# A change to a kernel

A Trainium2 kernel in raw Bass. Each change is traced through the code before it is run; then its result is given, and at the end why.

## The inputs

From the reference program:

~~~python
kernel_name = 'mk_seq_postln_d1_jaxref_r8_0adee2'
~~~

The reference program's inputs, by name, type and shape:

~~~text
L0_attn_x: float32 [4, 1024, 128]
L0_attn_Wq: float32 [128, 128]
L0_attn_Wk: float32 [128, 128]
L0_attn_Wv: float32 [128, 128]
L0_attn_Wo: float32 [128, 128]
L0_attn_Wg1: float32 [128, 8]
L0_attn_Wg2: float32 [8, 128]
L0_attn_ln_w: float32 [128]
L0_attn_ln_b: float32 [128]
L0_ffn_gate_w: float32 [128, 8]
L0_ffn_Wg: float32 [8, 128, 352]
L0_ffn_Wu: float32 [8, 128, 352]
L0_ffn_Wd: float32 [8, 352, 128]
L0_ffn_Sg: float32 [128, 176]
L0_ffn_Su: float32 [128, 176]
L0_ffn_Sd: float32 [176, 128]
~~~

## The kernel

This version passes the check below. Parts that the changes do not touch are left out, as marked.

~~~python
import math
from contextlib import ExitStack
import numpy as np
import concourse.bass as bass
from concourse import mybir
TOKENS, CH, HEADS, HD = 4096, 128, 16, 8
P = 128
H = P // 2
TILES = TOKENS // P
SEQ = 1024
BATCH_TILES = SEQ // P
EPS = 1e-5
U = 4
EXPERTS, TOP, INNER, SHARED = 8, 2, 352, 176
IC = 3
SC = 2
SLOTS = 2 * P
REGION = TOKENS + SLOTS
SLOT_TILES = (TOP * TOKENS + EXPERTS * (SLOTS - 1)) // SLOTS
DUMMY = SLOT_TILES - TOP * TOKENS // SLOTS
ROW = 132
DEST, WEIGHT = 128, 129
R = 4
QUADS = TILES // R
XR, KR, TR, VR, GR, SR, MR, HR = 4, 4, 3, 5, 3, 3, 8, 3
LAST_STEP = TILES + 5
SPLIT_FROM = 10
FINALS, FT = 8, TILES // 8
SUMS_ON_DVE = 4
FINALS_ON_DVE = (6,)
YROWS = TOP * TOKENS + (EXPERTS + DUMMY) * SLOTS
FAR_BELOW = -3.0e38
def constants():
    f = np.float32
    d = HD
    inv = (f(1.0) / np.power(f(10000.0), np.arange(0, d, 2, dtype=f) / f(d))).astype(f)
    ang = (np.arange(SEQ, dtype=f)[:, None] * inv[None, :]).astype(f).astype(np.float64)
    cos = np.concatenate([np.cos(ang), np.cos(ang)], -1)
    sin = np.concatenate([-np.sin(ang), np.sin(ang)], -1)
    tab = lambda a: np.tile(a.reshape(BATCH_TILES, P, d).transpose(1, 0, 2), (1, TOKENS // SEQ, 1)).reshape(P, TILES * d)
    row = np.arange(P)
    tri = (row[:, None] % H) <= np.arange(H)[None, :]
    own = (row[:, None] // HD) == (row[None, :] // HD)
    center = 0.5 * (np.eye(P) - 1.0 / P)
    parts = {"cos": tab(cos), "sin": tab(sin), "tri": tri, "own": own, "center": center, "identity": np.eye(P),
             "spread": (row[:, None] % 32) // HD == np.arange(4)[None, :],
             "countdown": np.tile(EXPERTS - np.arange(EXPERTS)[None, :], (P, 1)),
             "first": np.tile(np.arange(EXPERTS)[None, :] * REGION, (P, 1)),
             "row": np.arange(P)[:, None],
             "small": np.tile(np.array([[CH * EPS, EPS, -0.5]]), (P, 1))}
# ... lines 51 to 54 left out
def index_constants():
    p = np.arange(P)[:, None, None]
    pairs = (np.arange(TOP)[None, None, :] * TOKENS + np.arange(TILES)[None, :, None] + p * TILES).reshape(P, -1)
    return pairs.astype(np.int32)
def pad_rows():
    rows = np.zeros(((EXPERTS + DUMMY) * SLOTS, ROW), np.int32)
    rows[:, DEST] = TOP * TOKENS + np.arange(len(rows))
    return rows.view(np.float32)
def half_constants():
    r = np.arange(P)
    first = np.where(r[:, None] == 0, np.arange(EXPERTS)[None, :] * REGION, 0)
    return np.concatenate([r[:, None] < r[None, :], np.ones((P, P)), first], 1).astype(np.float16)
_, CONST_AT = constants()
CONST_W = sum(w for _, w in CONST_AT.values())
def build(nc, x, xT, Wqkv, Wg1T, Wg2, Wo, ln, gate_w, Wg, Wu, Wd, Sgu, Sd, consts, halves, indices, pads, out):
    f32, f16, i32, u32 = mybir.dt.float32, mybir.dt.float16, mybir.dt.int32, mybir.dt.uint32
    ALU, ACT, AX = mybir.AluOpType, mybir.ActivationFunctionType, mybir.AxisListType
    ctx = ExitStack()
    with ctx:
        sb = lambda n, s, d=f32: ctx.enter_context(nc.sbuf_tensor(n, s, d))
        ps = lambda n, s, d=f32: ctx.enter_context(nc.psum_tensor(n, s, d))
        sem = lambda n: ctx.enter_context(nc.semaphore(n))
        const_sb = sb("const_sb", [P, CONST_W])
        C = lambda k: const_sb[:, CONST_AT[k][0]:CONST_AT[k][0] + CONST_AT[k][1]]
# ... lines 79 to 82 left out
        w_gate = sb("w_gate", [P, P])
        g1T = sb("g1T", [HD, P])
        g2 = sb("g2", [HD, P])
        ln_w_b = sb("ln_w_b", [P, 2])
        wo = sb("wo", [P, P])
# ... lines 88 to 128 left out
        picked_places = sb("picked_places", [P, TOP, R, EXPERTS])
        place = sb("place", [P, QUADS, TOP, R], u32)
        ends = sb("ends", [P, EXPERTS], i32)
        pair_counts = sb("pair_counts", [P, EXPERTS])
# ... lines 133 to 142 left out
        FFN_LOADS = 16 * (3 + 2 + IC)
# ... lines 144 to 154 left out
        arena = ffn_staged[:, :, :, :].rearrange("p e g n -> p (e g n)")
        n = 0
        silu_gate = arena[:, n:n + 2 * IC * SLOTS].rearrange("p (a c n) -> p a c n", a=2, c=IC)
        n += 2 * IC * SLOTS
        hidden_T = arena[:, n:n + HR * IC * SLOTS].rearrange("p (a c n) -> p a c n", a=HR, c=IC)
        n += HR * IC * SLOTS
        scaled_y = arena[:, n:n + U * 2 * P].rearrange("p (a b n) -> p a b n", a=U, b=2)
        slots_T = sb("slots_T", [P, U, 2, SLOTS], f16)
        slot_meta = sb("slot_meta", [P, MR, 2, 2])
        shared_hidden_T = masked_energies[:, :, :, :].rearrange("p a b n -> p a (b n)").rearrange("p a (c n) -> p a c n", c=SC)
        shared_silu_T = v_spread[:, 0:4, :, :, :].rearrange("p a c i n -> p (a c i n)").rearrange("p (a c n) -> p a c n", a=2, c=SC)
        x1_flat = x1_rows[:, :, :, :].rearrange("p t c n -> p (t c n)")
        y0 = x1_flat[:, 0:TILES * P].rearrange("p (t c) -> p t c", c=P)
        y1 = x1_flat[:, TILES * P:2 * TILES * P].rearrange("p (t c) -> p t c", c=P)
        final_parts = sb("final_parts", [P, TILES, 6])
        final_mean_var = sb("final_mean_var", [P, TILES, 2])
        final_var = sb("final_var", [P, TILES])
        final_inverse = sb("final_inverse", [P, TILES])
        final_shift = sb("final_shift", [P, TILES])
        rows = nc.dram_tensor("rows", [(EXPERTS + 1) * REGION, ROW], f32).ap()
        row_halves = rows.bitcast(f16)
        ydram = nc.dram_tensor("ydram", [YROWS, P], f32).ap()
        b_in = ps("b_in", [P, 512])
        b_turn = ps("b_turn", [P, 512])
        b_es = ps("b_es", [P, 4, 512])
        b_o = ps("b_o", [P, 512])
        b_p = ps("b_p", [P, 512])
        products_ps = b_es[:, 3, 256:512]
        outT = b_o[:, 0:P]
        cos_ps = b_o[:, P:P + BATCH_TILES * HD]
        gate_ps = b_turn[:, 2 * P:3 * P]
        projected_out = b_p[:, 0:2 * P]
        x1T_ps = b_p[:, 2 * P:3 * P]
        logits_ps = b_p[:, 3 * P:3 * P + R * EXPERTS]
        rank_ps = b_p[:, 3 * P + R * EXPERTS:3 * P + 2 * R * EXPERTS]
        ends_ps = b_p[:, 3 * P + 2 * R * EXPERTS:3 * P + (2 * R + 1) * EXPERTS]
        n = P + BATCH_TILES * HD
        countdown_ps = b_o[:, n:n + EXPERTS]
        quad_logits = b_o[:, n + EXPERTS:n + (1 + R) * EXPERTS]
        shared_up_banks = [b_es[:, n, :] for n in range(4)]
        shared_y = [b_turn[:, :], b_in[:, :]]
        y_ps = [b_p[:, 0:SLOTS], b_in[:, 0:SLOTS]]
        sum_banks = [None] * SUMS_ON_DVE + [b_in[:, :], b_es[:, 3, :], b_turn[:, :], b_o[:, :]]
        up_banks = [(b_es[:, 0, :], b_es[:, 1, :], b_es[:, 2, :]), (b_es[:, 3, :], b_turn[:, :], b_o[:, :])]
        weights_loaded = sem("weights_loaded")
        x_loaded = sem("x_loaded")
        indices_loaded = sem("indices_loaded")
        ffn_loaded = sem("ffn_loaded")
        warm_zeroed = sem("warm_zeroed")
        setup_act = sem("setup_act")
        setup_products = sem("setup_products")
        setup_dve = sem("setup_dve")
        setup_pool = sem("setup_pool")
        shared_w_padded = sem("shared_w_padded")
        weights_padded = sem("weights_padded")
        weights_hi_done = sem("weights_hi_done")
        weights_lo_done = sem("weights_lo_done")
        projected = sem("projected")
        qk_silu_done = sem("qk_silu_done")
        v_done = sem("v_done")
        cos_done = sem("cos_done")
        sin_done = sem("sin_done")
        roped_done = sem("roped_done")
        turned = sem("turned")
        turns_copied = sem("turns_copied")
        gate_tanh_done = sem("gate_tanh_done")
        products_done = sem("products_done")
        products_masked = sem("products_masked")
        state_added = sem("state_added")
        attended = sem("attended")
        gated = sem("gated")
        bank_p_written = sem("bank_p_written")
        squares_summed = sem("squares_summed")
        var_eps_done = sem("var_eps_done")
        powers_done = sem("powers_done")
# ... lines 230 to 259 left out
        shared_y_done = sem("shared_y_done")
        shared_added = sem("shared_added")
        hidden_done = sem("hidden_done")
        expert_y_done = sem("expert_y_done")
        results_summed = sem("results_summed")
        first_added = sem("first_added")
        second_added = sem("second_added")
        final_stats = sem("final_stats")
        final_moments = sem("final_moments")
        final_var_eps = sem("final_var_eps")
        final_recip = sem("final_recip")
        final_rstd = sem("final_rstd")
        normalised = sem("normalised")
        normalised_by_dve = sem("normalised_by_dve")
        out_stored = sem("out_stored")
        xT_loaded = [sem(f"xT_loaded{k}") for k in range(XR)]
        expert_up_done = [sem(f"expert_up_done{c}") for c in range(IC)]
        expert_silu_done = [sem(f"expert_silu_done{c}") for c in range(IC)]
        energies_done = sem("energies_done")
        masked = [sem(f"masked{r}") for r in range(2)]
        slots_loaded = [sem(f"slots_loaded{k}") for k in range(U)]
        meta_loaded = [sem(f"meta_loaded{k}") for k in range(MR)]
        rows_scattered = [sem(f"rows_scattered{k}") for k in range(R)]
        yscaled = [sem(f"yscaled{k}") for k in range(U)]
        y_scattered = [sem(f"y_scattered{k}") for k in range(U)]
        results_loaded = [sem(f"results_loaded{k}") for k in range(FINALS)]
        block = ctx.enter_context(nc.Block())
        up_at = {TILES: 0, TILES + 1: 1, TILES + 3: 2, TILES + 5: 3}
        down_at = {TILES + 2: 0, TILES + 4: 1}
        UPS_IN_STEPS, DOWNS_IN_STEPS = len(up_at), len(down_at)
        def tile(t):
            return 0 <= t < TILES
        def quad_routed(s):
            t = s - 5
            return t // R if tile(t) and t % R == R - 1 else None
        def rank_step(g):
            return R * g + R - 1 + 5 + (3 if g < QUADS - 2 else QUADS - g)
        def quad_ranked(s):
            return next((g for g in range(QUADS) if rank_step(g) == s), None)
        def summed(q, n):
            return x_sb[:, FT * q + n, :] if q < SUMS_ON_DVE else sum_banks[q][:, n * P:(n + 1) * P]
        def slot_steps(body, n, after):
            for step in range(n + after):
                body(step // U, step % U)
        def exists(t, n=SLOT_TILES):
            return 0 <= t < n
        def stage(i, j, lag):
            k = j + lag
            return exists(U * i + k), U * i + k, k % U, i + k // U
        @block.sync
        def _(sp):
            sp.dma_start(w_raw[:, :], Wqkv).then_inc(weights_loaded, 16)
            sp.dma_start(const_sb[:, :], consts).then_inc(weights_loaded, 16)
            for k in range(XR):
                sp.dma_start(xT_ring[:, k, :], xT[:, k * P:(k + 1) * P]).then_inc(xT_loaded[k], 16)
            sp.dma_start(wo[:, :], Wo).then_inc(weights_loaded, 16)
            sp.dma_start(ln_w_b[:, :], ln).then_inc(weights_loaded, 16)
            sp.dma_start(destinations[:, :], indices).then_inc(indices_loaded, 16)
            for b in range(4):
                sp.dma_start(x_sb[:, 8 * b:8 * b + 8, :], x[SEQ * b:SEQ * (b + 1), :].rearrange("(t p) c -> p t c", p=P)).then_inc(x_loaded, 16)
            sp.dma_start(rows[EXPERTS * REGION:EXPERTS * REGION + DUMMY * SLOTS, :], pads[EXPERTS * SLOTS:, :]).then_inc(dummy_rows_stored, 16)
            w_down_chunks = w_down[:, :, :].rearrange("p e (c h) -> p e c h", c=IC)
            def load_ffn(part):
                if part == 0:
                    sp.dma_start(shared_staged[:, :, :], Sgu).then_inc(ffn_loaded, 16)
                    sp.dma_start(ffn_staged[:, :, 0, :], Wg.rearrange("e h i -> h e i")).then_inc(ffn_loaded, 16)
                if part == 1:
                    sp.dma_start(ffn_staged[:, :, 1, :], Wu.rearrange("e h i -> h e i")).then_inc(ffn_loaded, 16)
                    sp.dma_start(shared_w_down[:, 0, :], Sd[0:P, :]).then_inc(ffn_loaded, 16)
                    sp.wait_ge(shared_w_padded, 1)
                    sp.dma_start(shared_w_down[0:SHARED - P, 1, :], Sd[P:SHARED, :]).then_inc(ffn_loaded, 16)
                if part == 2:
                    for c in range(IC):
                        n = min(P, INNER - c * P)
                        sp.dma_start(w_down_chunks[0:n, :, c, :], Wd[:, c * P:c * P + n, :].rearrange("e i h -> i e h")).then_inc(ffn_loaded, 16)
            def turn_rows(t):
                if not tile(t):
                    return
                sp.wait_ge(x1T_lo_done, t + 1)
                sp.dma_start_transpose(x1_halves[:, t, 0, 0:2 * P].rearrange("p (a n) -> p a n", a=2), x1T[:, t, :, :].rearrange("p a n -> p (a n)")).then_inc(rows_turned[t % R], 16)
            def double_rows(g):
                for k in range(R):
                    sp.wait_ge(rows_turned[k], 16 * (g + 1))
                quad = x1_halves[:, R * g:R * g + R, :, 0:2 * P]
                sp.dma_start(quad[:, :, 1, :], quad[:, :, 0, :]).then_inc(rows_doubled[g % 2], 16)
            def rows_out(t):
                if tile(t - 1) and t % R == 0:
                    double_rows(t // R - 1)
                turn_rows(t)
# ... lines 349 to 363 left out
            for k in range(R):
                sp.wait_ge(rows_scattered[k], 32 * QUADS)
            sp.wait_ge(fill_rows_stored, 16 * EXPERTS)
            sp.wait_ge(dummy_rows_stored, 16)
            sp.wait_ge(weights_hi_done, 1 + EXPERTS); sp.wait_ge(weights_lo_done, 1 + EXPERTS)
            def load(i, j):
                t = U * i + j
                at = sp.value_load(tile_list[0:1, bass.ds(2 * t, 1)], min_val=0, max_val=EXPERTS * REGION + (DUMMY - 1) * SLOTS)
                at = sp.snap(at)
                if exists(t - U):
                    sp.wait_ge(expert_up_done[IC - 1], t - U + 1)
                    sp.wait_ge(table_loaded, 16)
                sp.dma_start_transpose(slots_T[:, j, :, :], row_halves[bass.ds(at, SLOTS), 0:2 * P]).then_inc(slots_loaded[j], 16)
                if exists(t - MR):
                    sp.wait_ge(y_scattered[j], 32 * (i - MR // U + 1))
                    sp.wait_ge(table_loaded, 16)
                sp.dma_start(slot_meta[:, t % MR, :, :], rows[bass.ds(at, SLOTS), DEST:DEST + 2].rearrange("(b p) w -> p b w", p=P)).then_inc(meta_loaded[t % MR], 16)
# ... lines 381 to 390 left out
            for q in range(FINALS):
                on_dve = sum(p <= q for p in FINALS_ON_DVE)
                if q in FINALS_ON_DVE:
                    sp.wait_ge(normalised_by_dve, FT * on_dve)
                else:
                    sp.wait_ge(normalised, FT * (q + 1 - on_dve))
                sp.dma_start(out[q * FT * P:(q + 1) * FT * P, :].rearrange("(t p) c -> p t c", p=P), x_sb[:, FT * q:FT * q + FT, :]).then_inc(out_stored, 16)
# ... lines 398 to 401 left out
        def _(pe):
            pe.wait_ge(weights_loaded, 128)
            def proj(t):
                if not tile(t):
                    return
                pe.wait_ge(xT_loaded[t % XR], 16 * (t // XR + 1))
                if tile(t - 1):
                    pe.wait_ge(v_done, t)
                x_t = xT_ring[:, t % XR, :]
                nc.tensor.matmul(b_in[:, 0:3 * P], x_t, w_raw[:, :], start=True, stop=True).then_inc(projected, 1)
            def turn(t):
                if not tile(t):
                    return
                pe.wait_ge(roped_done, t + 1)
                if tile(t - 1):
                    pe.wait_ge(turns_copied, t); pe.wait_ge(gate_tanh_done, t)
                nc.tensor.matmul(gate_ps, w_gate[:, :], xT_ring[:, t % XR, :], start=True, stop=True)
                nc.tensor.transpose(b_turn[:, 0:P], roped[:, t % KR, P:2 * P], C("identity"))
                nc.tensor.transpose(b_turn[:, P:2 * P], roped[:, t % KR, 0:P], C("identity")).then_inc(turned, 1)
# ... lines 421 to 434 left out
            def products_of(t):
                if not tile(t):
                    return
                pe.wait_ge(v_done, t + 1)
                if tile(t - 1):
                    pe.wait_ge(products_masked, t)
                k = t % KR
                nc.tensor.matmul(products_ps, roped[:, k, P:2 * P], v_rows[:, k, :, :].rearrange("p a n -> p (a n)"), start=True, stop=True).then_inc(products_done, 1)
            def attend(t):
# ... lines 444 to 447 left out
                if tile(t - 1):
                    pe.wait_ge(gated, t)
                first = t % BATCH_TILES == 0
                qT = turns[:, t % TR, 5 * P:6 * P]
                if not first:
                    pe.wait_ge(state_added, t - t // BATCH_TILES)
                    nc.tensor.matmul(outT, states[:, t % SR, :], qT, start=True, stop=False, skip_group_check=True)
                nc.tensor.matmul(outT[:, H:P], products[:, t % 2, 1, :], qT[:, H:P], start=first, stop=False, skip_group_check=True)
# ... lines 456 to 462 left out
            def bank_p(s):
                routed = quad_routed(s - 1)
                if not (tile(s - 2) or tile(s - 5) or quad_ranked(s) is not None):
                    return
                if tile(s - 3):
                    pe.wait_ge(x_summed, s - 2)
                if tile(s - 5):
                    pe.wait_ge(x1T_hi_done, s - 4); pe.wait_ge(x1T_lo_done, s - 4)
                if routed is not None:
                    pe.wait_ge(logits_read, routed + 1)
                if quad_ranked(s - 1) is not None:
                    pe.wait_ge(rank_read, quad_ranked(s - 1) + 1)
                last = None
# ... lines 476 to 484 left out
                ranked = quad_ranked(s)
                if ranked is not None:
                    pe.wait_ge(choice_marked, ranked + 1)
                    if ranked:
# ... lines 489 to 496 left out
                    last = nc.tensor.matmul(ranks, all_ones, earlier_marks, start=False, stop=True, skip_group_check=True)
                    if ranked == QUADS - 1:
                        for t in range(R + 1):
                            nc.tensor.matmul(ends_ps, all_ones, chosen[:, ranked % 2, t, :], start=(t == 0), stop=False)
# ... lines 501 to 508 left out
            def shared_up(q):
# ... lines 510 to 514 left out
                for c in range(SC):
                    if q:
                        pe.wait_ge(shared_hidden_done, 2 * q - 1 + c)
                    for gu in range(2):
# ... lines 519 to 522 left out
                        nc.tensor.matmul(bank, w, xl, start=False, stop=False)
                        nc.tensor.matmul(bank, wlo, xh, start=False, stop=True).then_inc(shared_up_done if gu else shared_gate_done, 1)
            def shared_down(q):
                k = q % 2
# ... lines 527 to 541 left out
            nc.tensor.matmul(b_p[:, P:2 * P], g1T[:, :], g2[:, :], start=True, stop=True)
            nc.tensor.matmul(b_p[:, 2 * P:3 * P], ln_b_cols[:, :], wo[:, :], start=True, stop=True).then_inc(setup_products, 1)
            proj(1)
            pe.wait_ge(setup_act, 4)
# ... lines 546 to 562 left out
            def expert_of(t):
                return pe.value_load(tile_list[0:1, bass.ds(2 * t + 1, 1)], min_val=0, max_val=EXPERTS - 1)
# ... lines 565 to 594 left out
            shared_down(QUADS - 1)
            pe.wait_ge(shared_added, QUADS)
            pe.wait_ge(weights_hi_done, 1 + EXPERTS); pe.wait_ge(weights_lo_done, 1 + EXPERTS)
            pe.wait_ge(rank_read, QUADS)
            def experts(i, j):
                t = U * i + j
                if exists(t):
                    if t:
                        owner[j] = expert_of(t)
                    up(i, j, owner[j])
                down(i, j, -2, owner[j - 2])
            slot_steps(experts, SLOT_TILES, 2)
            def group(a, q):
                return a[:, FT * q:FT * q + FT, :].rearrange("p t c -> p (t c)")
# ... lines 609 to 617 left out
        def _(act):
# ... lines 619 to 626 left out
            def silu_qk(t):
                act.wait_ge(projected, t + 1)
                if tile(t - KR):
                    act.wait_ge(cos_done, t - KR + 1); act.wait_ge(sin_done, t - KR + 1)
                nc.scalar.activation(qk[:, t % KR, :], b_in[:, 0:2 * P], ACT.Silu).then_inc(qk_silu_done, 1)
# ... lines 632 to 644 left out
            def queries_copy(t):
                if not tile(t):
                    return
                act.wait_ge(turned, t + 1)
                if tile(t - TR):
                    act.wait_ge(attended, t - TR + 1)
                for j in range(4):
                    nc.scalar.activation(turns[:, t % TR, j * P:(j + 1) * P], b_turn[:, P:2 * P], ACT.Copy, scale=C("spread")[:, j:j + 1])
            def keys_copy(t):
                if not tile(t):
                    return
                nc.scalar.activation(turns[:, t % TR, 4 * P:6 * P], b_turn[:, 0:2 * P], ACT.Copy).then_inc(turns_copied, 1)
                if tile(t - GR):
                    act.wait_ge(gated, t - GR + 1)
                nc.scalar.activation(gate_tanh[:, t % GR, :], gate_ps, ACT.Tanh, scale=0.5).then_inc(gate_tanh_done, 1)
            def x1T_hi(t):
                if not tile(t):
                    return
                nc.scalar.activation(x1T[:, t, 0, :], x1T_ps, ACT.Copy).then_inc(x1T_hi_done, 1)
            def squares(t):
                if not tile(t):
                    return
                if tile(t - 1):
                    act.wait_ge(squares_summed, t)
                if tile(t - 2):
                    act.wait_ge(var_eps_done, t - 1)
                nc.scalar.activation(squares_out[:, :], projected_out[:, 0:P], ACT.Square, accum_out=stat[:, t % 2, 0:1]).then_inc(squares_summed, 1)
            def normalise(t):
                if not tile(t):
                    return
                act.wait_ge(x1_shift_done, t + 1)
                nc.scalar.activation(x_sb[:, t, :], x_plus[:, t % 2, :], ACT.Identity, scale=rstd[:, 1 - t % 2, 1:2], bias=x1_shift[:, t % 2:t % 2 + 1]).then_inc(x1_done, 1)
            def weigh(g):
                act.wait_ge(gap_done, g + 1)
                nc.scalar.activation(gap_tanh[:, :], gap[:, g % 2, :], ACT.Tanh, scale=0.5).then_inc(gap_tanh_done, 1)
                act.wait_ge(gap_tanh_done, g + 1)
                for c in range(TOP):
                    ins = nc.scalar.activation(x1_rows[:, R * g:R * g + R, c, WEIGHT:WEIGHT + 1], gap_tanh[:, :].unsqueeze(2), ACT.Copy,
                                               scale=(0.5, -0.5)[c], bias=0.5)
                ins.then_inc(weighed, 1)
            def split(e):
                if e < 0:
                    act.wait_ge(ffn_loaded, FFN_LOADS)
                    nc.scalar.activation(shared_hi[:, :, 0:SHARED], shared_staged[:, :, :], ACT.Copy).then_inc(weights_hi_done, 1)
                else:
                    nc.scalar.activation(w_hi[:, e, :, 0:INNER], ffn_staged[:, e, :, :], ACT.Copy).then_inc(weights_hi_done, 1)
            def shared(q):
                for c in range(SC):
                    act.wait_ge(shared_gate_done, 2 * q + c + 1)
                    if q >= 2:
                        act.wait_ge(shared_hidden_done, 2 * (q - 2) + c + 1)
                    elif q == 0 and c == 0:
                        act.wait_ge(attended, TILES)
                    nc.scalar.activation(shared_silu_T[:, q % 2, c, :], shared_up_banks[c], ACT.Silu).then_inc(shared_silu_done, 1)
            act.wait_ge(setup_pool, 4)
            silu_qk(0); v_copy(0)
            act.wait_ge(setup_products, 1)
            nc.scalar.activation(w_gate[:, :], b_p[:, P:2 * P], ACT.Copy).then_inc(setup_act, 1)
            nc.scalar.activation(rhs2[:, P:], b_p[:, 0:P], ACT.Copy, scale=math.sqrt(CH)).then_inc(setup_act, 1)
            nc.scalar.activation(bias_row[:, :], b_p[:, 2 * P:3 * P], ACT.Copy).then_inc(setup_act, 1)
            silu_qk(1); v_copy(1)
            queries_copy(0)
            silu_qk(2); v_copy(2)
            for s in range(LAST_STEP + 1):
# ... lines 709 to 718 left out
                if quad_ranked(s) is not None:
                    weigh(quad_ranked(s))
                if s >= SPLIT_FROM and (s - SPLIT_FROM) % 2 == 0 and (s - SPLIT_FROM) // 2 <= EXPERTS:
                    split((s - SPLIT_FROM) // 2 - 1)
                if s in up_at:
                    shared(up_at[s])
            for q in range(UPS_IN_STEPS, QUADS):
                shared(q)
            def silu(i, j, c):
                t = U * i + j
                if exists(t - 2) and c == 0:
                    act.wait_ge(hidden_done, t - 1)
                act.wait_ge(expert_up_done[c], t + 1)
                nc.scalar.activation(silu_gate[:, j % 2, c, :], up_banks[j % 2][c][:, 0:SLOTS], ACT.Silu).then_inc(expert_silu_done[c], 1)
            def scale(i, j, lag):
                ok, t, k, r = stage(i, j, lag)
                if not ok:
                    return
                act.wait_ge(expert_y_done, t + 1); act.wait_ge(meta_loaded[t % MR], 16 * (t // MR + 1))
                if exists(t - U):
                    act.wait_ge(y_scattered[k], 32 * r)
                for b in range(2):
                    ins = nc.scalar.activation(scaled_y[:, k, b, :], y_ps[k % 2][:, b * P:(b + 1) * P], ACT.Copy, scale=slot_meta[:, t % MR, b, 1:2])
                ins.then_inc(yscaled[k], 1)
            def experts(i, j):
                if exists(U * i + j):
                    for c in range(IC):
                        silu(i, j, c)
                scale(i, j, -2)
# ... lines 748 to 757 left out
        def _(dve):
# ... lines 759 to 762 left out
            nc.vector.tensor_scalar(ln_b_cols[:, :], ones[:, :], ln_w_b[:, 1:2], None, ALU.mult).then_inc(setup_dve, 1)
            def rope_cos(t):
                if not tile(t):
                    return
                dve.wait_ge(qk_silu_done, t + 1)
                cos = cos_ps[:, t % BATCH_TILES * HD:(t % BATCH_TILES + 1) * HD].unsqueeze(1).broadcast_to([P, 2 * HEADS, HD])
                nc.vector.tensor_tensor(roped[:, t % KR, :].rearrange("p (h d) -> p h d", d=HD),
                                        qk[:, t % KR, :].rearrange("p (h d) -> p h d", d=HD), cos, ALU.mult).then_inc(cos_done, 1)
            def rope_add(t):
                if not tile(t):
                    return
                dve.wait_ge(cos_done, t + 1); dve.wait_ge(sin_done, t + 1)
                nc.vector.tensor_tensor(roped[:, t % KR, :], roped[:, t % KR, :], turned_qk[:, t % 2, :], ALU.add).then_inc(roped_done, 1)
            def mask(t, r):
                if not tile(t):
                    return
                dve.wait_ge(products_done if r else energies_done, t + 1)
                if tile(t - 2) and r == 0:
                    dve.wait_ge(attended, t - 1)
                tri = C("tri").unsqueeze(1).unsqueeze(1).broadcast_to([P, 2, 4, H])
                nc.vector.tensor_tensor(masked_energies[:, t % 2, 2 * r:2 * r + 2, :].rearrange("p c (b n) -> p c b n", n=H),
                                        b_es[:, 2 * r:2 * r + 2, 0:256].rearrange("p c (b n) -> p c b n", n=H), tri, ALU.mult).then_inc(masked[r], 1)
            def mask_products(t):
                if not tile(t):
                    return
                if tile(t - 2):
                    dve.wait_ge(state_added, t - 1 - (t - 1) // BATCH_TILES)
                nc.vector.tensor_tensor(products[:, t % 2, :, :], products_ps.rearrange("p (a n) -> p a n", a=2),
                                        C("own").unsqueeze(1).broadcast_to([P, 2, P]), ALU.mult).then_inc(products_masked, 1)
            def gate(t):
                if not tile(t):
                    return
                dve.wait_ge(attended, t + 1)
                if t == 0:
                    dve.wait_ge(gate_tanh_done, 1)
                nc.vector.scalar_tensor_tensor(out=gated_out[:, t % 2, :], in0=gate_tanh[:, t % GR, :], scalar=1.0, in1=outT,
                                               op0=ALU.add, op1=ALU.mult).then_inc(gated, 1)
            def add_x(t):
                if not tile(t):
                    return
                if t == 0:
                    dve.wait_ge(x_biased, 1)
                dve.wait_ge(powers_done, t + 1)
                nc.vector.scalar_tensor_tensor(out=x_plus[:, t % 2, :], in0=projected_out[:, P:2 * P], scalar=rstd[:, t % 2, 0:1], in1=x_sb[:, t, :],
                                               op0=ALU.mult, op1=ALU.add).then_inc(x_summed, 1)
            def x1_shifted(t):
                if not tile(t):
                    return
                if not tile(t + 1):
                    dve.wait_ge(powers_done, t + 2)
                dve.wait_ge(x1_moments, t + 1)
                nc.vector.tensor_scalar(x1_shift[:, t % 2:t % 2 + 1], stat[:, 1 - t % 2, 1:2], rstd[:, 1 - t % 2, 1:2], -1.0,
                                        ALU.mult, ALU.mult).then_inc(x1_shift_done, 1)
            def x_stats(t):
                if not tile(t):
                    return
                dve.wait_ge(x_summed, t + 1)
                nc.vector.bn_stats(moment_parts[:, t % 2, :], x_plus[:, t % 2, :]).then_inc(x1_stats, 1)
            def x_moments(t):
                if not tile(t):
                    return
                dve.wait_ge(x1_stats, t + 1)
                nc.vector.bn_aggr(stat[:, 1 - t % 2, 1:3], moment_parts[:, t % 2, :]).then_inc(x1_moments, 1)
            def x1T_lo(t):
                if not tile(t):
                    return
                dve.wait_ge(x1T_hi_done, t + 1)
                nc.vector.tensor_tensor(x1T[:, t, 1, :], x1T_ps, x1T[:, t, 0, :], ALU.subtract).then_inc(x1T_lo_done, 1)
            link = [0]
            def route(ins):
                link[0] += 1
                ins.then_inc(route_step, 1)
            def last_routed():
                dve.wait_ge(route_step, link[0])
            wide = lambda a: a.unsqueeze(2).broadcast_to([P, R, EXPERTS])
            countdown = countdown_ps.unsqueeze(1).broadcast_to([P, R, EXPERTS])
            logits = quad_logits.rearrange("p (t e) -> p t e", e=EXPERTS)
            def take_logits(g):
                dve.wait_ge(bank_p_written, R * g + R - 1 + 5 - 1)
                nc.vector.tensor_copy(quad_logits, logits_ps).then_inc(logits_read, 1)
            def score(values, c):
                route(nc.vector.tensor_reduce(top_logits[:, c, :], values, AX.X, ALU.max))
                last_routed()
                route(nc.vector.tensor_tensor(is_top[:, :, :], values, wide(top_logits[:, c, :]), ALU.is_equal))
            def settle(g, c):
                last_routed()
                route(nc.vector.tensor_tensor(is_top[:, :, :], is_top[:, :, :], countdown, ALU.mult))
                last_routed()
                route(nc.vector.tensor_reduce(top_score[:, :], is_top[:, :, :], AX.X, ALU.max))
                last_routed()
                route(nc.vector.tensor_tensor(one_hot[:, g % 2, c, :, :], countdown, wide(top_score[:, :]), ALU.is_equal))
            def choose_first(g):
                dve.wait_ge(logits_read, g + 1)
                score(logits, 0)
                settle(g, 0)
            def choose_second(g):
                last_routed()
                route(nc.vector.scalar_tensor_tensor(out=rest_logits[:, :, :], in0=one_hot[:, g % 2, 0, :, :], scalar=FAR_BELOW, in1=logits,
                                                     op0=ALU.mult, op1=ALU.add))
                last_routed()
                score(rest_logits[:, :, :], 1)
            def mark(g):
                last_routed()
                nc.vector.tensor_tensor(chosen[:, g % 2, 0:R, :], one_hot[:, g % 2, 0, :, :], one_hot[:, g % 2, 1, :, :], ALU.add).then_inc(choice_marked, 1)
                if g >= 2:
                    dve.wait_ge(gap_tanh_done, g - 1)
                nc.vector.tensor_tensor(gap[:, g % 2, :], top_logits[:, 0, :], top_logits[:, 1, :], ALU.subtract).then_inc(gap_done, 1)
            def sum_marks(g):
                dve.wait_ge(choice_marked, g + 1)
                with nc.allow_low_precision("whole numbers up to 32, exact in either type"):
                    nc.vector.tensor_reduce(chosen[:, 1 - g % 2, R, :], chosen[:, g % 2, :, :].rearrange("p t e -> p e t"), AX.X, ALU.add).then_inc(marks_summed, 1)
            def choices(s):
                for g in range(QUADS):
                    spread = 1 if g < QUADS - 2 else 0
                    routed = R * g + R - 1 + 5
                    if s == routed:
                        choose_first(g)
                    if s == routed + (g < QUADS - 1):
                        choose_second(g)
                    if s == routed + (g < QUADS - 1) + spread:
                        settle(g, 1)
                        mark(g)
                    if s == routed + 1 + 2 * spread and g < QUADS - 1:
                        sum_marks(g)
            def locate(g):
                dve.wait_ge(bank_p_written, rank_step(g) - 1)
                nc.vector.tensor_tensor(picked_places[:, :, :, :], one_hot[:, g % 2, :, :, :],
                                        rank_ps.rearrange("p (t e) -> p t e", e=EXPERTS).unsqueeze(1).broadcast_to([P, TOP, R, EXPERTS]),
                                        ALU.mult).then_inc(rank_read, 1)
                dve.wait_ge(rank_read, g + 1)
                with nc.allow_low_precision("whole numbers below 2^24, exact in either type"):
                    nc.vector.tensor_reduce(place[:, g, :, :], picked_places[:, :, :, :], AX.X, ALU.add).then_inc(placed, 1)
            def shared_add(q):
                dve.wait_ge(shared_y_done, q + 1); dve.wait_ge(x1_done, R * q + R)
                nc.vector.tensor_tensor(x_sb[:, R * q:R * q + R, :], shared_y[q % 2].rearrange("p (t c) -> p t c", t=R), x_sb[:, R * q:R * q + R, :],
                                        ALU.add).then_inc(shared_added, 1)
            def shared_hidden(q):
                if q == 0:
                    dve.wait_ge(attended, TILES)
                for c in range(SC):
                    dve.wait_ge(shared_up_done, 2 * q + c + 1); dve.wait_ge(shared_silu_done, 2 * q + c + 1)
                    if q >= 2 and c == 0:
                        dve.wait_ge(shared_y_done, q - 1)
                    nc.vector.tensor_tensor(shared_hidden_T[:, q % 2, c, :], shared_silu_T[:, q % 2, c, :],
                                            shared_up_banks[2 + c], ALU.mult).then_inc(shared_hidden_done, 1)
            def split_lo(e):
                dve.wait_ge(weights_hi_done, e + 2)
                if e < 0:
                    nc.vector.tensor_tensor(shared_lo[:, :, 0:SHARED], shared_staged[:, :, :], shared_hi[:, :, 0:SHARED], ALU.subtract).then_inc(weights_lo_done, 1)
                else:
                    nc.vector.tensor_tensor(w_lo[:, e, :, 0:INNER], ffn_staged[:, e, :, :], w_hi[:, e, :, 0:INNER], ALU.subtract).then_inc(weights_lo_done, 1)
            table_link = [0]
            def table():
                def chain(ins):
                    table_link[0] += 1
                    ins.then_inc(table_step, 1)
                    dve.wait_ge(table_step, table_link[0])
                dve.wait_ge(bank_p_written, LAST_STEP - 1)
                chain(nc.vector.tensor_copy(base[:, :], ends_ps))
                nc.vector.tensor_copy(ends[:, :], base[:, :]).then_inc(table_made, 1)
                chain(nc.vector.tensor_tensor(pair_counts[:, :], base[:, :], C("first"), ALU.subtract))
                chain(nc.vector.tensor_scalar(counts_up[:, :], pair_counts[:, :], float(SLOTS - 1), None, ALU.add))
                chain(nc.vector.tensor_scalar(tiles_int[:, :], counts_up[:, :], SLOTS.bit_length() - 1, None, ALU.logical_shift_right))
                chain(nc.vector.tensor_copy(tile_sums[0][:, :], tiles_int[:, :]))
                for n in range(3):
                    d = 1 << n
                    nc.vector.tensor_copy(tile_sums[n + 1][:, 0:d], tile_sums[n][:, 0:d]).then_inc(table_step, 1)
                    table_link[0] += 1
                    chain(nc.vector.tensor_tensor(tile_sums[n + 1][:, d:], tile_sums[n][:, d:], tile_sums[n][:, 0:EXPERTS - d], ALU.add))
                chain(nc.vector.tensor_scalar(ended[:, :], tile_sums[3][:, :], C("row"), None, ALU.is_le))
                chain(nc.vector.tensor_tensor(ended_tiles[:, :], ended[:, :], tile_sums[0][:, :], ALU.mult))
                chain(nc.vector.tensor_reduce(entry[:, 0:1], ended[:, :], AX.X, ALU.add))
                chain(nc.vector.tensor_reduce(entry[:, 1:2], ended_tiles[:, :], AX.X, ALU.add))
                chain(nc.vector.tensor_tensor(entry[:, 2:3], C("row"), entry[:, 1:2], ALU.subtract))
                chain(nc.vector.tensor_scalar(entry[:, 3:4], entry[:, 2:3], float(SLOTS), None, ALU.mult))
                chain(nc.vector.tensor_scalar(entry[:, 4:5], entry[:, 0:1], float(REGION), None, ALU.mult))
                chain(nc.vector.tensor_tensor(entry[:, 5:6], entry[:, 3:4], entry[:, 4:5], ALU.add))
                chain(nc.vector.tensor_scalar(entry[:, 6:7], entry[:, 0:1], float(EXPERTS - 1), None, ALU.min))
                nc.vector.tensor_copy(tile_entries[:, :], entry[:, 5:7]).then_inc(table_made, 1)
                chain(nc.vector.tensor_scalar(real_tiles[:, :], C("countdown")[:, EXPERTS - U:], tile_sums[3][:, EXPERTS - 1:], -1.0, ALU.add, ALU.add))
                nc.vector.tensor_scalar(real_scatters[:, :], real_tiles[:, :], U.bit_length() - 1, 5, ALU.logical_shift_right, ALU.logical_shift_left).then_inc(table_made, 1)
            nc.vector.tensor_copy(cos_ps, C("cos")[:, 0:BATCH_TILES * HD]).then_inc(setup_dve, 1)
            dve.wait_ge(setup_dve, 4)
            for t in range(2):
                rope_cos(t); rope_add(t)
            rope_cos(2)
            nc.vector.tensor_copy(countdown_ps, C("countdown")).then_inc(countdown_set, 1)
            nc.vector.tensor_copy(router_w_hi[:, :], router_w[:, :]).then_inc(setup_dve, 1)
            dve.wait_ge(setup_dve, 5); dve.wait_ge(countdown_set, 1)
            nc.vector.tensor_tensor(router_w_lo[:, :], router_w[:, :], router_w_hi[:, :], ALU.subtract).then_inc(setup_dve, 1)
            nc.vector.memset(chosen[:, :, :, :], 0.0).then_inc(setup_dve, 1)
            nc.vector.memset(w_hi_rows[:, :, INNER:], 0.0).then_inc(weights_padded, 1)
            nc.vector.memset(w_lo_rows[:, :, INNER:], 0.0).then_inc(weights_padded, 1)
            nc.vector.memset(shared_hi[:, :, SHARED:], 0.0).then_inc(weights_padded, 1)
            nc.vector.memset(shared_lo[:, :, SHARED:], 0.0).then_inc(weights_padded, 1)
            dve.wait_ge(indices_loaded, 16); dve.wait_ge(setup_pool, 4)
            nc.vector.tensor_copy(x1_rows[:, :, :, DEST:DEST + 1].bitcast(i32), destinations[:, :].rearrange("p (t c) -> p t c", c=TOP).unsqueeze(3)).then_inc(destinations_set, 1)
            for s in range(LAST_STEP + 1):
                for r in range(2):
                    mask(s - 1, r)
                mask_products(s - 1)
                if s >= TILES - 1:
                    split_lo(s - TILES)
                if s >= 5:
                    dve.wait_ge(x1T_hi_done, min(s - 3, TILES)); dve.wait_ge(squares_summed, min(s - 1, TILES))
                x1T_lo(s - 4)
                if quad_ranked(s) is not None:
                    locate(quad_ranked(s))
                rope_add(s + 2)
                add_x(s - 2)
                x1_shifted(s - 3)
                gate(s - 1)
                if quad_routed(s) is not None:
                    take_logits(quad_routed(s))
                x_stats(s - 2)
                x_moments(s - 2)
                choices(s)
                rope_cos(s + 3)
                if s == LAST_STEP:
                    table()
                if s - 1 in down_at:
                    shared_add(down_at[s - 1])
                if s in up_at:
                    shared_hidden(up_at[s])
            for q in range(DOWNS_IN_STEPS, QUADS - 1):
                shared_add(q)
                if q + 2 < QUADS:
                    shared_hidden(q + 2)
                if q + 4 < EXPERTS:
                    split_lo(q + 4)
            def hidden(i, j, c):
                t = U * i + j
                dve.wait_ge(expert_silu_done[c], t + 1)
                if c == 0 and exists(t - HR):
                    dve.wait_ge(expert_y_done, t - HR + 1)
                ins = nc.vector.tensor_tensor(hidden_T[:, t % HR, c, :], silu_gate[:, j % 2, c, :], up_banks[j % 2][c][:, SLOTS:], ALU.mult)
                if c == IC - 1:
                    ins.then_inc(hidden_done, 1)
            shared_add(QUADS - 1)
            def experts(i, j):
                for c in range(IC):
                    hidden(i, j, c)
            slot_steps(experts, SLOT_TILES, 0)
            def final_scale(q):
                cols = slice(FT * q, FT * q + FT)
                dve.wait_ge(final_recip, q + 1)
                if q not in FINALS_ON_DVE:
                    nc.vector.scalar_tensor_tensor(out=final_shift[:, cols], in0=final_mean_var[:, cols, 0], scalar=-1.0, in1=final_inverse[:, cols],
                                                   op0=ALU.mult, op1=ALU.mult).then_inc(final_rstd, 1)
                    return
                for n in range(FT):
                    t = FT * q + n
                    nc.vector.tensor_scalar(x_sb[:, t, :], summed(q, n), final_mean_var[:, t, 0:1], final_inverse[:, t:t + 1],
                                            ALU.subtract, ALU.mult).then_inc(normalised_by_dve, 1)
            for q in range(FINALS):
                if q < SUMS_ON_DVE:
# ... lines 1019 to 1023 left out
                    dve.wait_ge(second_added, q + 1)
                else:
                    dve.wait_ge(results_summed, q - SUMS_ON_DVE + 1)
                for n in range(FT):
# ... lines 1028 to 1036 left out
        def _(pool):
# ... lines 1038 to 1044 left out
            def rope_sin(t):
                if not tile(t):
                    return
                pool.wait_ge(qk_silu_done, t + 1)
                if tile(t - 2):
                    pool.wait_ge(roped_done, t - 1)
                sin = const_sb[:, CONST_AT["sin"][0] + t * HD:CONST_AT["sin"][0] + (t + 1) * HD].rearrange("p (s d) -> p s d", s=2)
                sin = sin.unsqueeze(1).broadcast_to([P, 2 * HEADS, 2, HD // 2])
                swapped = bass.AP(qk, offset=(t % KR) * 2 * P + HD // 2, ap=[[KR * 2 * P, P], [HD, 2 * HEADS], [-(HD // 2), 2], [1, HD // 2]])
                nc.gpsimd.tensor_tensor(turned_qk[:, t % 2, :].rearrange("p (h s d) -> p h s d", s=2, d=HD // 2), swapped, sin, ALU.mult).then_inc(sin_done, 1)
            def add_state(t):
                if not tile(t) or (t + 1) % BATCH_TILES == 0:
                    return
                pool.wait_ge(products_masked, t + 1)
                if tile(t + 1 - SR):
                    pool.wait_ge(attended, t + 2 - SR)
                to = states[:, (t + 1) % SR, :]
                if t % BATCH_TILES == 0:
                    nc.gpsimd.tensor_copy(to, products[:, t % 2, 0, :]).then_inc(state_added, 1)
                else:
                    pool.wait_ge(state_added, t - t // BATCH_TILES)
                    nc.gpsimd.tensor_tensor(to, states[:, t % SR, :], products[:, t % 2, 0, :], ALU.add).then_inc(state_added, 1)
            def powers(s):
# ... lines 1068 to 1079 left out
            def scatter(t, c):
                if t % R == 0 and c == 0:
                    pool.wait_ge(placed, t // R + 1); pool.wait_ge(weighed, t // R + 1); pool.wait_ge(destinations_set, 1)
                    for k in range(R):
                        pool.wait_ge(rows_turned[k], 16 * (t // R + 1))
                if t % R == 0 and c == 1:
                    pool.wait_ge(rows_doubled[t // R % 2], 16 * (t // R // 2 + 1))
                nc.gpsimd.indirect_dma_start(out=rows, out_offset=bass.IndirectOffsetOnAxis(ap=place[:, t // R, c, t % R:t % R + 1], axis=0),
                                             in_=x1_rows[:, t, c, :], in_offset=None).then_inc(rows_scattered[t % R], 16)
            def bias(g):
                if g == 0:
                    pool.wait_ge(x_loaded, 64); pool.wait_ge(setup_act, 4)
                xq = x_sb[:, R * g:R * g + R, :]
                nc.gpsimd.tensor_tensor(xq, xq, bias_row[:, :].unsqueeze(1).broadcast_to([P, R, P]), ALU.add).then_inc(x_biased, 1)
# ... lines 1094 to 1096 left out
            for s in range(LAST_STEP + 1):
                first = ready.pop(0) if ready else None
                powers(s)
                if first is not None:
                    scatter(first, 0)
                add_state(s - 1)
                rope_sin(s + 3)
                if first is not None:
                    scatter(first, 1)
                if s >= TILES and ready:
                    more = ready.pop(0)
                    scatter(more, 0)
                    scatter(more, 1)
                if s < QUADS:
                    bias(s)
                if quad_ranked(s) is not None:
                    ready += range(R * quad_ranked(s), R * quad_ranked(s) + R)
            for t in ready:
                scatter(t, 0); scatter(t, 1)
            def scatter_results(t):
                j = t % U
                pool.wait_ge(table_made, 1); pool.wait_ge(yscaled[j], t // U + 1)
                for b in range(2):
                    nc.gpsimd.indirect_dma_start(out=ydram, out_offset=bass.IndirectOffsetOnAxis(ap=slot_meta[:, t % MR, b, 0:1].bitcast(u32), axis=0),
                                                 in_=scaled_y[:, j, b, :], in_offset=None).then_inc(y_scattered[j], 16)
# ... lines 1122 to 1131 left out
def kernel(**inputs):
# ... lines 1133 to 1146 left out
    for name, array in data.items():
        array = _np.ascontiguousarray(array)
        arrays["in_" + name] = array
        args[name] = nc.dram_tensor("in_" + name, array.shape, _mybir.dt.from_np(array.dtype), kind="ExternalInput").ap()
    out = nc.dram_tensor("out_0", (TOKENS, CH), _mybir.dt.float32, kind="ExternalOutput").ap()
# ... lines 1152 to 1155 left out
~~~

## The check

Each version is built for the chip and then run in the instruction-level simulator with its race detector on. The run must end, and the outputs must be finite and agree with the reference within bounds. A version can fail by a data race, a semaphore race, a deadlock, NaN or inf, wrong values, a read of memory that it has not written, or a refusal by the build. The simulator fills memory that was never written with NaN and refuses most reads of bytes that still belong to an earlier tile.

## Change 1, to the kernel above

~~~diff
--- before.py
+++ after.py
@@ -293,7 +293,7 @@
             t = s - 5
             return t // R if tile(t) and t % R == R - 1 else None
         def rank_step(g):
-            return R * g + R - 1 + 5 + (3 if g < QUADS - 2 else QUADS - g)
+            return R * g + R - 1 + 5 + (4 if g < QUADS - 2 else QUADS - g)
         def quad_ranked(s):
             return next((g for g in range(QUADS) if rank_step(g) == s), None)
         def summed(q, n):
@@ -961,6 +961,9 @@
                 for r in range(2):
                     mask(s - 1, r)
                 mask_products(s - 1)
+                if 1 <= s <= TILES:
+                    choices(s - 1)
+                    rope_cos(s + 2)
                 if s >= TILES - 1:
                     split_lo(s - TILES)
                 if s >= 5:
@@ -976,8 +979,8 @@
                     take_logits(quad_routed(s))
                 x_stats(s - 2)
                 x_moments(s - 2)
-                choices(s)
-                rope_cos(s + 3)
+                if s >= TILES:
+                    choices(s)
                 if s == LAST_STEP:
                     table()
                 if s - 1 in down_at:
~~~

### Trace

1. The diff, hunk by hunk.
 - `rank_step(g)`: for g < 6 the offset goes from 3 to 4. It drives `quad_ranked`, hence the rank matmuls in `bank_p`, `locate`, `weigh` and the scatter list (b_p, `chosen`, `one_hot`, `rank_read`).
 - New early block for `1 <= s <= TILES`: `choices(s - 1)` and `rope_cos(s + 2)` run right after `mask_products(s - 1)`. They touch `cos_ps`, `countdown_ps` and `quad_logits` (all in b_o), `roped`, `one_hot`, `chosen`, `route_step` and `cos_done`.
 - The late pair is removed; `choices(s)` stays late only for s >= TILES.

2. Rank steps. QUADS = 8 and LAST_STEP = 37. The values are 12, 16, 20, 24, 28, 32 for g = 0..5, then 34 and 37. They are distinct. For g < 6 the rank step equals `quad_routed` of g+1 (12, 16, ...). `bank_p` skips nothing from s = 2 to 37, so after step s `bank_p_written` is s-1. `locate` waits `rank_step(g) - 1` and `take_logits(g)` waits 4g+7, which is s-1 at s = 4g+8. At step 13 the PE waits for both `logits_read` and `rank_read`, and both are produced in DVE step 12. The counts close.

3. Coverage of the moved calls. Early calls cover `choices(0..31)` in steps 1..32; late calls cover 32..37. Step 32 runs both, in order. `rope_cos(3)` now comes at step 1 and `rope_cos(31)` at step 29; the prologue covers 0..2. `rope_add(s + 2)` follows `rope_cos(s + 2)` in the same step and waits `cos_done`. No call is lost.

4. Are the marks ready for the ranks? For g = 0: routed 8, `choose_first` at step 9, `choose_second` at 10, `mark` at 11, `sum_marks` at 12, rank at 12. The PE waits `choice_marked, ranked + 1`. For g = 5: `mark` at 31, `sum_marks` at 32 early, rank at 32. For g = 6: `take_logits` at 32 precedes the late `choices(32)`; `mark` at 33, rank at 34. `quad_logits` of g is last read at step 4g+10 and overwritten at 4g+12. The order holds.

5. Does `rope_cos` overwrite `roped[:, t % KR]` too soon? `rope_cos(t)` at step t-2 follows `mask(t-3, 1)`, which waits `products_done` t-2; so the product of tile t-4 is finished. Its transposes come before its use in attention. `silu_qk(t)` waits `cos_done` for t-4 only, so the one-step delay makes no visible cycle.

6. Which bank do the moved reads use? `cos_ps = b_o[:, P:...]`, with `countdown_ps` and `quad_logits` behind it, share one 512-word bank with `outT = b_o[:, 0:P]`, on all quadrants. `attend(t)` on the PE writes `outT`. The Trainium skill's PSUM page says that a TensorE write and a VectorE read in one bank and quadrant at once are a collision, even at disjoint columns.

7. What kept them apart before? `attend(s-1)` can only finish after `mask_products(s-1)`, because it reads `products[:, t % 2, 1, :]`. `gate(s-1)` waits `attended, s`. The old `choices(s)` and `rope_cos(s + 3)` stood after that gate and before the masks of step s+1, which supply the next attend's operands. The old window therefore had the PE out of b_o.

8. What keeps them apart now? In step s the new calls stand after `mask_products(s - 1)` and before `gate(s - 1)`. At s = 1, `mask_products(0)` increments `products_masked`, and the DVE goes on to `rope_cos(3)`, reading `cos_ps`. Attend(0) has its masked operands at that point and writes `outT`. `rope_cos(3)` waits only for `qk_silu_done, 4`, not for `attended`. At a middle trip, s = 9: `choices(8)` runs `choose_first(0)`, reading `logits` and `countdown` while attend(8) may write. The printed wait `pe.wait_ge(gated, t)` needs only gate(7), from step 8.

9. Could an unprinted PE wait order attend(s-1) after the reads? Part of `attend` and the PE step loop are left out. An incidental order could come from the PE waiting for `rope_add(s + 2)`, through `turn(s + 2)`, before attend(s-1); ACT's prologue `queries_copy(0)` suggests a shorter turn lead, though it does not prove one. No such order would cover `choices(s - 1)` by design, and none is printed.

10. Weighing. Ring, count and deadlock questions close. The open fault is the unordered DVE read of b_o beside the PE's attention writes, first possible at step 1 with `rope_cos(3)` and repeated in every later step. It is a PSUM bank conflict, met before any value can be compared. The forecast is a data race; the residual doubt is the unprinted PE order.

Verdict before the run: it fails with a data race (chance of passing: 6 in 100).

### Result

The version failed with a data race.

~~~text
PsumBankConflict: PSUM bank conflict (core 0): PE WRITE(b_o) and the earlier DVE READ(b_o) both use PSUM bank 6, partitions 0-31, and nothing orders them: the earlier instruction is DVE instruction #23 and engine PE is only synchronized with DVE instructions through #22.
Prior Instruction I-9288 : DVE TensorTensor wait:S[qk_silu_done]>=4 out=[dt.float32@roped_set+768:[[1024, 128], [1, 256]]] in=[dt.float32@qk_set+768:[[1024, 128], [1, 256]], dt.float32@b_o_set+152:[[512, 128], [0, 32], [1, 8]]] op=AluOpType.mult  update:S[cos_done]++1
Current Instruction I-1442 :  PE Matmult wait:S[masked1]>=1 out=[dt.float32@b_o_set+64:[[512, 128], [1, 64]]] in=[dt.float32@turns_set+704:[[2304, 128], [1, 64]], dt.float32@products_set+128:[[512, 128], [1, 128]]] start_tensor_calc=True stop_tensor_calc=False tile_size=(128, 128) tile_position=(0, 0) 
~~~

## Trying a fix

Step 8 found it: DVE #23 is `rope_cos(3)`, with `qk_silu_done` 4 and `cos_ps`; the PE matmul waiting for `masked1` 1 is attend(0) writing `outT[:, H:P]`. PE synchronization through #22 stops before that read. `choices(s - 1)` stands in the same unsafe window before the gate.

~~~diff
--- before.py
+++ after.py
@@ -962,7 +962,4 @@
                     mask(s - 1, r)
                 mask_products(s - 1)
-                if 1 <= s <= TILES:
-                    choices(s - 1)
-                    rope_cos(s + 2)
                 if s >= TILES - 1:
                     split_lo(s - TILES)
@@ -976,4 +973,6 @@
                 x1_shifted(s - 3)
                 gate(s - 1)
+                if 1 <= s <= TILES:
+                    choices(s - 1)
                 if quad_routed(s) is not None:
                     take_logits(quad_routed(s))
@@ -982,4 +981,5 @@
                 if s >= TILES:
                     choices(s)
+                rope_cos(s + 3)
                 if s == LAST_STEP:
                     table()
~~~

Both groups of b_o reads now follow `gate(s - 1)`, which waits for the attend, and precede the masks of the next attend. Only `rope_cos` returns to its old place, since `rope_add(s + 2)` comes before the gate. The delayed choices and rank offset 4 stay: marks land at 4g+11, ranks at 4g+12. The remaining risk is the later scatter's wait on `rows_doubled`, whose order partly rests on left-out `powers` lines, and the unprinted rank matmuls. Chance of passing: 83 in 100.

The patched version passed the check.

The run confirms the order that the patch supplies; the patched version was not run on a chip. It cures the fault, but gives up the early place of `rope_cos` and any overlap of `choices(s - 1)` with the attend. The head of the step, before the masks, would keep these reads apart as well, but on the DVE queue that is the passing kernel's order; it was not run. "Both groups of b_o reads now follow `gate(s - 1)`": `rope_cos(3)` in step 0 follows no gate, and is safe because it stands ahead of `mask(0, r)`. "marks land at 4g+11, ranks at 4g+12": for g = 6 and 7 they land at 33 and 36, and at 34 and 37. No run tested the `choices` move alone.

## Why change 1 failed

The message says that nothing orders the two accesses to the bank, and the chip's rule is on the Trainium skill's PSUM page: a TensorE write and a VectorE read in one bank and quadrant at the same time collide, even at disjoint columns. In the passing kernel `rope_cos(3)` ran in step 0, ahead of `mask(0, r)`, and later ones behind `gate(s - 1)`. On a chip, if the two overlapped in time, the run would end with status 1004 and the read would mostly get wrong data; this was not run on a chip.

The trace in hindsight. The forecast before the first run was right, for the right cause; step 8 decided it.
False parts:
- Step 4, "last read at step 4g+10": for g = 6 and 7 `choose_second` runs at 33 and 36.
- Step 9, "No such order would cover `choices(s - 1)`": it precedes `rope_add(s + 2)` on the in-order DVE queue, so that order would cover it where `rope_add` exists.
- Step 10, "repeated in every later step": early b_o reads end at step 31.

Step 7 rests on left-out waits of `attend`, since the printed states matmul waits only `gated` and `state_added`; the message shows `masked1` for tile 0 only. The patched version relies on the same waits, and its pass bears them out. The first result settles step 9's doubt for `rope_cos(3)`: no PE order existed.

To carry over. When a PSUM read is moved on its queue, earlier or later, find what kept the PE out of that bank at the old place, and check that it still does, counting every name that aliases the bank. It may be a wait ahead of the read, or a signal behind the read for which the PE waits.
